# A change to a kernel

A Trainium2 kernel in raw Bass. Each change is traced through the code before it is run; then its result is given, and at the end why.

## The inputs

From the reference program:

~~~python
kernel_name = 'mk_seq_preln_d1_jaxref_r8_e99c20'
~~~

The reference program's inputs, by name, type and shape:

~~~text
L0_attn_hidden_size: float32 [2, 1024, 512]
L0_attn_Wq_c: float32 [192, 512]
L0_attn_bq_c: float32 [192]
L0_attn_Wq_up: float32 [6144, 192]
L0_attn_bq_up: float32 [6144]
L0_attn_Wkv_c: float32 [128, 512]
L0_attn_bkv_c: float32 [128]
L0_attn_Wkv_up: float32 [8192, 64]
L0_attn_bkv_up: float32 [8192]
L0_attn_Wo: float32 [512, 128]
L0_attn_bo: float32 [512]
L0_ffn_k0: bool [512, 512]
L0_ffn_s0: float32 []
L0_ffn_k1: bool [512, 512]
L0_ffn_s1: float32 []
L0_ffn_k2: bool [512, 512]
L0_ffn_s2: float32 []
~~~

## The kernel

This version passes the check below. Parts that the changes do not touch are left out, as marked.

~~~python
from contextlib import ExitStack
import numpy as np
import concourse.bass as bass
from concourse import mybir
F32 = mybir.dt.float32
F32R = mybir.dt.float32r
F16 = mybir.dt.float16
U8 = mybir.dt.uint8
I32 = mybir.dt.int32
ACT = mybir.ActivationFunctionType
ALU = mybir.AluOpType
AX = mybir.AxisListType
ds = bass.ds
P = 128
NH = 32
NOPE, ROPE, VH = 128, 64, 128
QHEAD = NOPE + ROPE
QL, KVL = 192, 64
QB = QL - P
HID = 512
KT = HID // P
BATCH, SEQ = 2, 1024
TOK = BATCH * SEQ
TT = TOK // P
BLK = 512
NB = TOK // BLK
UN = BLK // P
# ... lines 28 to 38 left out
HG = 4
LIFT = float(12 * np.log(2.0))
NORM_MAX = 23.0
TINY = 1e-30
def f32(ap):
    return ap.bitcast(F32)
def prepare(nc, dram, keep):
    with ExitStack() as ctx:
        sb = lambda n, s, d=F32: ctx.enter_context(nc.sbuf_tensor(n, s, d))
        ps = lambda n: ctx.enter_context(nc.psum_tensor(n, [P, 512], F32))
        sem = lambda n: ctx.enter_context(nc.semaphore(n))
        raw = [sb(f"raw{i}", [P, HG, R_N]) for i in range(2)]
        full = sb("w_full", [P, HG, 2, P])
        split = [sb(f"w_split{i}", [P, HG, 3, P], F32R) for i in range(2)]
        wcA, wcB, bqk, bqr = (sb(n, [P, NH]) for n in ("wcA", "wcB", "bqk", "bqr"))
        wcAH, wcAL, wcBHL = (sb(n, [P, NH], F32R) for n in ("wcAH", "wcAL", "wcBHL"))
        scales = sb("scales", [P, HG, 2, ROPE])
        x_all = sb("x_all", [P, TT, HID])
        xn, xnH, xnL = keep["x0"], keep["w0"], sb("xnL", [P, KT, BLK], F32R)
        cT = xn[0:NH].rearrange("p t d -> p (t d)")
        wl = sb("w_latent", [P, KT, 3 * P])
        wlH, wlL = sb("w_latentH", [P, KT, 3 * P], F32R), sb("w_latentL", [P, KT, 3 * P], F32R)
# ... lines 61 to 67 stand in the diff
        std, rstd = sb("std", [P, UN]), sb("rstd", [P, UN])
        eps, ones, spare, bsum = (sb(n, [P, 1]) for n in ("eps", "ones", "spare_p", "bqk_sum"))
        kvf, qaf, qbf = sb("kvf", [P, BLK]), sb("qaf", [P, BLK]), sb("qbf", [P, BLK])
        psA, psB, psC = ps("psA"), ps("psB"), ps("psC")
        psT = [ps("psT0"), ps("psT1")]
        psN = ps("psN")
        psE, psF = ps("psE"), ps("psF")
        raw_in = [sem(f"raw_in{i}") for i in range(2)]
        split_out = [sem(f"split_out{i}") for i in range(2)]
        x_half = sem("x_half")
        bias_in, w_in, x_in, absorbed, emptied, rope_done, half_done, split_done, const = (
            sem(n) for n in ("bias_in", "w_in", "x_in", "absorbed", "emptied", "rope_done", "half_done", "split_done", "const"))
        stats, std_done, rstd_done, xn_ready, xn_used, xnH_ready, xnL_ready, wlH_ready, wlL_ready = (
            sem(n) for n in ("stats_p", "std_done", "rstd_done", "xn_ready", "xn_used", "xnH_ready", "xnL_ready",
                             "wlH_ready", "wlL_ready"))
        proj_done, proj_out, latent_low, n_done, n_high, n_out = (
# ... lines 84 to 91 stand in the diff
        W = 66
        B0 = UN * KVL
        REACH, TERM, TOP = 3, 6, 7
        vA = psE[:, 0:HG * W].rearrange("p (h c) -> p h c", c=W)
        vB = psF[:, 0:HG * W].rearrange("p (h c) -> p h c", c=W)
        ident = keep["ident"]
        block = ctx.enter_context(nc.Block())
        def turns(eng, head, turn):
            head(0)
            with eng.Fori(0, NB - 1) as n:
                turn(n, n + 1)
            turn(NB - 1, None)
        @block.gpsimd
        def _(pool):
            for free in (emptied, proj_out, latent_low, n_out, split_done, xn_used, xnL_ready, xnL_ready, *split_out):
                pool.sem_inc(free, 1)
            nc.gpsimd.memset(ident[:], 0.0).then_inc(const, 1)
            nc.gpsimd.memset(ones[:], 1.0).then_inc(const, 1)
# ... lines 110 to 117 stand in the diff
            nc.gpsimd.tensor_tensor(wlL[:], wl[:], f32(wlH[:]), ALU.subtract).then_inc(wlL_ready, 1)
            def scale_rope(n, i):
                pool.wait_ge(raw_in[i], 16 * n + 16)
                pool.wait_ge(split_done, 2 * n + i + 1)
                nc.gpsimd.tensor_tensor(full[:, :, :, KVL:P], raw[i][:, :, R_QR:R_N].rearrange("p h (s c) -> p h s c", s=2),
                                        scales[:], ALU.mult).then_inc(rope_done, 1)
            def low_latents(n, which):
                tok = ds(n * BLK, BLK)
                for j in which:
                    src, rows, part = ((kvf, P, "kvT"), (qaf, P, "qa"), (qbf, P, "qb"))[j]
                    pool.wait_ge(proj_out, 3 * n + j + 2)
# ... lines 129 to 134 stand in the diff
                scale_rope(n, 1)
            scale_rope(NB - 1, 0)
            low_latents(NB - 1, (0,))
            scale_rope(NB - 1, 1)
            low_latents(NB - 1, (1, 2))
        @block.sync
        def _(sp):
            def load(g, i):
                sp.dma_start(raw[i][:], dram["raw"][g].rearrange("p (h c) -> p h c", h=HG)).then_inc(raw_in[i], 16)
# ... lines 144 to 147 left out
            def store(g, i):
                sp.dma_start(dram["weff"][g].rearrange("h p c -> p h c"),
                             f32(split[i][:].rearrange("p h t c -> p h (t c)"))).then_inc(split_out[i], 16)
# ... lines 151 to 153 left out
            sp.dma_start(wl[:], dram["wlT"].rearrange("(k p) c -> p k c", p=P)).then_inc(w_in, 16)
# ... lines 155 to 161 left out
            with sp.Fori(0, groups // 2 - 1) as g2:
                for i in range(2):
                    sp.wait_ge(half_done, 4 * g2 + 2 * i + 1)
                    load(2 * g2 + i + 2, i)
                    sp.wait_ge(split_done, 2 * g2 + i + 2)
                    store(2 * g2 + i, i)
            for i in range(2):
                sp.wait_ge(split_done, groups + i)
                store(groups - 2 + i, i)
            for i in range(2):
                sp.wait_ge(split_out[i], 16 * (groups // 2) + 1)
# ... lines 173 to 176 left out
        def _(pe):
            mm = nc.tensor.matmul
            def turned(n, tiles):
                for t in tiles:
                    pe.wait_ge(xnL_ready, UN * n + t + 1)
                    pe.wait_ge(xn_ready, UN * n + t + 1)
                    for k in range(KT):
                        last = nc.tensor.transpose(psT[t % 2][:, k * P:(k + 1) * P], xn[:, t, k * P:(k + 1) * P], ident[:])
                    last.then_inc(xn_used, 1)
            def project(n, which):
# ... lines 187 to 189 left out
                for j in which:
                    out, c = (psA, psB, psC)[j], slice(j * P, (j + 1) * P)
# ... lines 192 to 196 left out
            def absorb(n, i):
                pe.wait_ge(raw_in[i], 16 * n + 16)
                pe.wait_ge(emptied, 2 * n + i + 1)
                for h in range(HG):
                    right = raw[i][:, h, R_WK:R_WK + W]
                    mm(vA[:, h, :], raw[i][:, h, 0:P], right, start=True, stop=True)
# ... lines 203 to 209 stand in the diff
                    last = mm(psN[:, B0:B0 + 1], wabs[:, k, 0:P], ones[:], start=(k == 0), stop=(k == KT - 1))
                last.then_inc(bound_done, 1)
                pe.wait_ge(wlL_ready, 1)
            def turn_back(n):
# ... lines 214 to 216 left out
            def turn(n, nxt):
                if nxt is None:
                    project(n, (0,))
                    pe.wait_ge(wabs_ready, 3)
                    for c in (1, 2):
                        for k in range(KT):
                            last = mm(psT[0][:, c - 1:c], wabs[:, k, c * P:(c + 1) * P], ones[:], start=(k == 0),
                                      stop=(k == KT - 1))
                    last.then_inc(qbound_done, 1)
# ... lines 226 to 235 left out
                if nxt is not None:
                    turned(nxt, (2, 3))
                turn_back(n)
                if nxt is not None:
# ... lines 240 to 245 stand in the diff
                tok, out = slice(n * BLK, (n + 1) * BLK), banks[n][0:NH, :]
                pe.wait_ge(latent_low, 3 * n + 4)
                mm(out, wcAH[:], keep["qaH"][:, tok], start=True, stop=False)
                mm(out, wcAH[:], keep["qaL"][:, tok], start=False, stop=False)
# ... lines 250 to 252 left out
                if n == 1:
                    pe.wait_ge(q_step, REACH)
                    pe.wait_ge(n_out, NB + 1)
                    mm(psN[:, B0 + 1:B0 + 2], ones_all[:], reach[:, 0:1], start=True, stop=True).then_inc(reach_done, 1)
                if n == 2:
                    pe.wait_ge(q_step, TERM)
                    pe.wait_ge(proj_out, 3 * NB)
                    mm(psB[0:1, 0:P], term[:], ident[:], start=True, stop=True).then_inc(term_turned, 1)
            pe.wait_ge(q_step, TOP)
            mm(psN[:, B0 + 2:B0 + 3], ones_all[0:1, :], top[0:1, :], start=True, stop=True).then_inc(top_spread, 1)
            for n in range(NB):
                pe.wait_ge(cT_out, n + 1)
                for t in range(UN * n, UN * (n + 1)):
                    last = nc.tensor.transpose(psA[:, t * NH:(t + 1) * NH], cT[:, t * P:(t + 1) * P], ident[0:NH, 0:NH])
            last.then_inc(c_done, 1)
        @block.scalar
        def _(act):
            def deviation(n):
                act.wait_ge(stats, 2 * UN * n + 2 * UN)
                nc.scalar.activation(std[:], mv[:, :, 1], ACT.Sqrt, bias=eps[:]).then_inc(std_done, 1)
            def read_turned(n, tiles):
                for t in tiles:
                    act.wait_ge(xn_used, UN * n + t + 2)
                    nc.scalar.activation(xnH[:, :, t * P:(t + 1) * P], psT[t % 2][:].rearrange("p (k c) -> p k c", k=KT),
                                         ACT.Copy).then_inc(xnH_ready, 1)
            def read_absorbed(n, i):
                g = 2 * n + i
                act.wait_ge(absorbed, g + 1)
                act.wait_ge(split_done, g + 1)
                heads = ds(g * HG, HG)
                nc.scalar.activation(full[:, :, 0, 0:KVL], vA[:, :, 0:KVL], ACT.Copy, scale=SCALE)
                nc.scalar.activation(full[0:QB, :, 1, 0:KVL], vB[0:QB, :, 0:KVL], ACT.Copy, scale=SCALE)
                nc.scalar.activation(wcA[:, heads], vA[:, :, KVL], ACT.Copy, scale=SCALE)
                nc.scalar.activation(wcB[0:QB, heads], vB[0:QB, :, KVL], ACT.Copy, scale=SCALE)
# ... lines 287 to 300 stand in the diff
                    out, src, hi = ((kvf, psA, "kvTH"), (qaf, psB, "qaH"), (qbf, psC, "qbH"))[j]
                    act.wait_ge(proj_done, 3 * n + j + 1)
                    if j == 0:
                        act.wait_ge(k_scaled, 1)
                    factor, bias = (scale[:, 0:1], kbias[:, 0:1]) if j == 0 else (1.0, pb[:, j:j + 1])
                    nc.scalar.activation(out[:], src[:], ACT.Identity, bias=bias, scale=factor)
                    nc.scalar.activation(keep[hi][:, tok], src[:], ACT.Identity, bias=bias, scale=factor).then_inc(proj_out, 1)
            def turn(n, nxt):
                if nxt is not None:
                    deviation(nxt)
                act.wait_ge(n_out, n + 1)
                act.wait_ge(latent_low, 3 * n + 1)
                if nxt is not None:
# ... lines 314 to 331 stand in the diff
                                     bias=bsum[0:NH, :]).then_inc(cT_out, 1)
        @block.vector
        def _(dve):
            v = nc.vector
            def norm(n):
                rows = lambda t: x_all[:, ds(UN * n + t, 1), :].rearrange("p o d -> p (o d)")
                dve.wait_ge(x_half if isinstance(n, int) else x_in, 16 * n + 16)
                v.memset(spare[:], 0.0)
                for t in range(UN):
                    if t == 2 and isinstance(n, int):
# ... lines 342 to 351 left out
                for t in range(UN):
                    v.tensor_scalar(xn[:, t, :], rows(t), mv[:, t, 0:1], rstd[:, t:t + 1],
                                    ALU.subtract, ALU.mult).then_inc(xn_ready, 1)
            def low_turned(n, tiles):
                for t in tiles:
                    dve.wait_ge(xnH_ready, UN * n + t + 1)
                    at = (slice(None), slice(None), slice(t * P, (t + 1) * P))
                    v.tensor_tensor(xnL[at], psT[t % 2][:].rearrange("p (k c) -> p k c", k=KT), f32(xnH[at]),
                                    ALU.subtract).then_inc(xnL_ready, 1)
            def split_absorbed(n, i):
                g = 2 * n + i
                heads = ds(g * HG, HG)
                dve.wait_ge(raw_in[i], 16 * n + 16)
                v.scalar_tensor_tensor(out=bqk[:, heads], in0=raw[i][:, :, R_BK], scalar=SCALE,
                                       in1=raw[i][:, :, R_BQ], op0=ALU.mult, op1=ALU.mult)
# ... lines 367 to 375 stand in the diff
                v.tensor_tensor(low, full[:, :, 0, :], f32(high), ALU.subtract)
                dve.wait_ge(half_done, 2 * g + 2)
                v.tensor_tensor(split[i][QB:P, :, 2, :], full[0:QB, :, 1, :], f32(split[i][0:QB, :, 2, :]),
                                ALU.subtract).then_inc(split_done, 1)
            def scales_of_latents():
                dve.wait_ge(bound_done, 1)
                dve.wait_ge(wabs_ready, 2)
                v.scalar_tensor_tensor(out=bound[:, 0:1], in0=psN[:, B0:B0 + 1], scalar=NORM_MAX, in1=pbabs[:, 0:1],
                                       op0=ALU.mult, op1=ALU.add).then_inc(bound_out, 1)
                dve.wait_ge(bound_out, 1)
                v.tensor_scalar(bound[:, 0:1], bound[:, 0:1], TINY, None, ALU.max).then_inc(bound_out, 1)
                dve.wait_ge(bound_out, 2)
                v.tensor_scalar(power[:].bitcast(I32), bound[:, 0:1].bitcast(I32), 0x7F800000, None,
                                ALU.bitwise_and).then_inc(power_out, 1)
                dve.wait_ge(power_out, 1)
                v.reciprocal(scale[:], power[:]).then_inc(scale_out, 1)
                v.tensor_scalar(kinv[:], power[:], 2.0 ** -14, None, ALU.mult)
                v.tensor_scalar(keep["inv"][0:KVL, :], power[0:KVL, :], 2.0 ** -14, None, ALU.mult)
                v.tensor_scalar(keep["inv"][KVL:P, :], power[0:KVL, :], 2.0 ** -14, None, ALU.mult)
                dve.wait_ge(scale_out, 1)
                v.tensor_scalar(scale[:], scale[:], 2.0 ** 14, None, ALU.mult).then_inc(scale_out, 1)
# ... lines 397 to 411 stand in the diff
                v.tensor_scalar(keep["beff"][KVL:P, :], bqr[KVL:P, :], SCALE, None, ALU.mult).then_inc(q_step, 1)
                dve.wait_ge(q_step, 4)
                v.reduce_max(btop[:], keep["beff"][:], AX.X, apply_absolute_value=True).then_inc(q_step, 1)
                dve.wait_ge(q_step, 5)
                dve.wait_ge(reach_done, 1)
                v.scalar_tensor_tensor(out=term[:], in0=psN[:, B0 + 1:B0 + 2], scalar=btop[:, 0:1], in1=kinv[:],
                                       op0=ALU.add, op1=ALU.mult).then_inc(q_step, 1)
                dve.wait_ge(term_turned, 1)
                v.reduce_max(top[0:1, :], psB[0:1, 0:P], AX.X).then_inc(q_step, 1)
                dve.wait_ge(top_spread, 1)
                v.tensor_scalar(qpower[:], psN[:, B0 + 2:B0 + 3], TINY, None, ALU.max).then_inc(q_step, 1)
                dve.wait_ge(q_step, 8)
                v.tensor_scalar(qpower[:].bitcast(I32), qpower[:].bitcast(I32), 0x7F800000, None,
                                ALU.bitwise_and).then_inc(q_step, 1)
                dve.wait_ge(q_step, 9)
                v.tensor_scalar(keep["unscale"][:], qpower[:], 2.0 ** -14, None, ALU.mult).then_inc(q_step, 1)
                dve.wait_ge(q_step, 10)
                v.reciprocal(qpower[:], keep["unscale"][:]).then_inc(q_step, 1)
                dve.wait_ge(q_step, 11)
                v.tensor_tensor(keep["qscale"][:], qpower[:], kinv[:], ALU.mult).then_inc(q_step, 1)
                dve.wait_ge(q_step, 12)
                v.tensor_scalar(keep["beff"][:], keep["beff"][:], keep["qscale"][:, 0:1], None, ALU.mult)
# ... lines 434 to 437 left out
            def turn(n, nxt):
# ... lines 439 to 441 left out
                    low_turned(nxt, (0, 1))
                split_absorbed(n, 0)
                if nxt is not None:
# ... lines 445 to 451 stand in the diff
                    dve.wait_ge(wc_high, 2)
                    v.tensor_tensor(wcAL[:], wcA[:], f32(wcAH[:]), ALU.subtract)
                    v.tensor_tensor(wcBHL[QB:P, :], wcB[0:QB, :], f32(wcBHL[0:QB, :]), ALU.subtract).then_inc(wc_ready, 1)
                dve.wait_ge(n_done, n + 1)
                four = psN[:, 0:UN * KVL].rearrange("p (u c) -> p u c", u=UN)
                kvn = keep["kvn"][:, ds(UN * n, UN), :]
                v.tensor_copy(kvn[:, :, 0:KVL], four).then_inc(n_high, 1)
# ... lines 459 to 470 stand in the diff
    with ExitStack() as ctx:
        sb = lambda n, s, d=F32: ctx.enter_context(nc.sbuf_tensor(n, s, d))
        sem = lambda n: ctx.enter_context(nc.semaphore(n))
# ... lines 474 to 477 left out
        qef = [sb(f"qef{i}", [P, BLK]) for i in range(2)]
# ... lines 479 to 481 left out
        PTH = [sb(f"PTH{i}", [P, KEYT, BLK], F16) for i in range(2)]
        PTL = [sb(f"PTL{i}", [P, KEYT, BLK], F16) for i in range(2)]
        wvs = sb("wv_scaled", [P, VH])
# ... lines 485 to 491 stand in the diff
        X = ctx.enter_context(nc.psum_tensor("X", [P, 2, BLK], F32))
        O = ctx.enter_context(nc.psum_tensor("O", [P, BLK], F32))
        V = ctx.enter_context(nc.psum_tensor("V", [P, BLK], F32))
        wv_in = [sem(f"wv_in{i}") for i in range(2)]
        row_in = [sem(f"row_in{i}") for i in range(2)]
# ... lines 497 to 507 stand in the diff
        def steps(eng, body, after=2):
            for b in range(NB):
                for h in (0, 1):
                    body(b * NH + h, b, h, h)
                with eng.Fori(1, NH // 2 - 1) as pair:
                    for par in range(2):
                        body(b * NH + 2 * pair + par, b, 2 * pair + par, par)
                for h in (NH - 2, NH - 1):
                    body(b * NH + h, b, h, h % 2)
            for g in range(NG, NG + after):
                body(g, NB, g - NG, g % 2)
        def exists(g):
            return not isinstance(g, int) or 0 <= g < NG
        def turns(g, par):
            return g // 2 + 1 if isinstance(g, int) else (g - par) // 2 + 1
        @block.sync
        def _(sp):
            def load(g, weights, par):
                sp.wait_ge(q_filled, g - 1)
                sp.dma_start(f32(weff[par][:].rearrange("p t c -> p (t c)")), weights).then_inc(weff_in[par], 16)
            two_on = dram["weff_h"][2:NH]
# ... lines 529 to 535 left out
            def body(g, b, h, par):
                if exists(g + 2):
                    load(g + 2, two_on[h] if not isinstance(g, int) else dram["weff_h"][(h + 2) % NH], par)
                if exists(g - 1):
                    last = 1 - par
                    sp.wait_ge(recip_ready, g)
                    sp.dma_start(dram["row"][last].rearrange("(p u) -> p u", u=UN),
                                 recip[:, last * UN:(last + 1) * UN]).then_inc(recip_out, 16)
# ... lines 544 to 547 left out
        def _(pool):
            copied = sem("wv_copied")
# ... lines 550 to 552 left out
            nc.gpsimd.tensor_scalar(unit[:], unit[:], keep["inv"][:], None, ALU.mult).then_inc(ones_set, 1)
            pool.wait_ge(ones_set, 3)
            def ahead(b):
                row, row2 = keep["row"], keep["row2"]
                if b == 1:
# ... lines 558 to 563 left out
                    nc.gpsimd.tensor_scalar(row2[:, :, 0], row[:], 2.0, None, ALU.mult)
                    nc.gpsimd.tensor_scalar(row2[:, :, 1], row[:], -1.0, None, ALU.mult)
                if b == 2:
                    pool.wait_ge(ffn_in, 16 * 9)
                    nc.gpsimd.tensor_scalar(keep["w0"][:], keep["flags"][:, 0], 2.0, -1.0, ALU.mult, ALU.add)
                if b == 3:
                    for t in range(UN):
# ... lines 571 to 577 stand in the diff
                if isinstance(h, int) and h == 1 and 0 < b < NB:
                    pool.wait_ge(wv_split, g - 1)
                    pool.wait_ge(onorm_low, g - 2)
                    ahead(b)
                if exists(g):
                    if not isinstance(g, int) or g >= 2:
                        pool.wait_ge(wv_split, g - 1)
                    pool.dma_start(wv[par][:], dram["wv"][h]).then_inc(wv_in[par], 16)
                if exists(g - 1):
                    i = 1 - par
                    if not isinstance(g, int) or g >= 3:
                        pool.wait_ge(wv_done, g - 2)
                    pool.wait_ge(wv_in[i], 16 * turns(g - 1, i))
                    nc.gpsimd.tensor_tensor(wvH[i][:], wv[i][:], unit[:], ALU.mult).then_inc(copied, 1)
                    nc.gpsimd.tensor_tensor(wvs[:], wv[i][:], unit[:], ALU.mult).then_inc(copied, 1)
                    nc.gpsimd.tensor_tensor(wvHL[i][0:KVL, :], wv[i][0:KVL, :], unit[0:KVL, :], ALU.mult)
                    pool.wait_ge(copied, 2 * g)
                    nc.gpsimd.tensor_tensor(wvHL[i][KVL:P, :], wvs[KVL:P, :], f32(wvH[i][KVL:P, :]),
                                            ALU.subtract).then_inc(wv_split, 1)
                if exists(g - 2):
                    if not isinstance(g, int) or exists(g - 1):
                        pool.wait_ge(wv_split, g)
                    pool.wait_ge(row_in[par], 16 * turns(g - 2, par))
                    pool.wait_ge(o_out, g - 1)
# ... lines 602 to 605 left out
                    nc.gpsimd.tensor_tensor(turned(onormH[:]), turned(osum[:]), row, ALU.mult).then_inc(onorm_high, 1)
                    nc.gpsimd.tensor_tensor(turned(onorm[0:KVL, :]), turned(osum[0:KVL, :]), row[0:KVL],
                                            ALU.mult).then_inc(onorm_high, 1)
                    pool.wait_ge(onorm_high, 2 * g - 2)
                    nc.gpsimd.tensor_tensor(turned(onormLH[KVL:P, :]), turned(osum[0:KVL, :]), row[0:KVL],
                                            ALU.mult).then_inc(onorm_ready, 1)
                    pool.wait_ge(onorm_ready, g - 1)
                    nc.gpsimd.tensor_tensor(onormLH[0:KVL, :], onorm[0:KVL, :], f32(onormH[0:KVL, :]),
                                            ALU.subtract).then_inc(onorm_low, 1)
# ... lines 615 to 620 left out
        def _(pe):
            mm = nc.tensor.matmul
            def project_queries(nxt, b, i):
# ... lines 624 to 630 left out
                mm(O[:], w[:, 2, :], keep["qbL"][:, tok], start=False, stop=True).then_inc(q_filled, 1)
# ... lines 632 to 639 left out
            def body(g, b, h, par):
                on, one, two = exists(g), exists(g - 1), exists(g - 2)
                batch = ((g - 1) // NH if isinstance(g, int) else b) // 2
                def scores(u):
                    if u == 0:
                        pe.wait_ge(q_low, g + 1)
# ... lines 646 to 658 left out
                def pv_low():
                    for kt in range(KEYT):
                        half = slice(kt % 2 * KVL, (kt % 2 + 1) * KVL)
                        ins = mm(O[half, :], keep["kvn"][:, batch * KEYT + kt, 0:KVL], PTL[1 - par][:, kt, :],
                                 start=False, stop=(kt >= KEYT - 2))
                    ins.then_inc(pv_done, 1)
                def next_queries():
                    if not isinstance(g, int) or g >= 2:
                        pe.wait_ge(o_out, g - 1)
                    project_queries(g + 1, (g + 1) // NH if isinstance(g, int) else b, 1 - par)
                for u in range(UN):
                    if (one, on)[u // 2]:
# ... lines 671 to 673 left out
                    if on:
                        scores(u)
                    if u == 0 and on and exists(g + 1):
                        next_queries()
                    if u == 1 and isinstance(g, int) and g == NG:
                        pe.wait_ge(vsum_out, 1)
                        pe.wait_ge(ffn_in, 16 * 9)
                        for t in range(UN):
                            mm(projection[t], keep["vsum"][:, t * P:(t + 1) * P], keep["wo"][:],
# ... lines 683 to 689 stand in the diff
                        pv_high(4, 5)
                    if u == 2 and one:
                        pv_high(5, KEYT)
                    if u == 2 and two:
# ... lines 694 to 696 left out
                        mm(V[:], wvH[par][:], onormH[:], start=False, stop=False)
                        mm(V[:], wvHL[par][:], onormLH[:], start=False, stop=isinstance(h, int) and h == 1).then_inc(wv_done, 1)
# ... lines 699 to 701 left out
                if isinstance(h, int) and h == 1 and on:
# ... lines 703 to 710 left out
        def _(act):
            def high(g, k, unit, p):
                act.wait_ge(x_filled, event(g, k))
                part = 4 * (k % 2)
                nc.scalar.activation(PTH[p][:, part:part + 4, unit * P:(unit + 1) * P],
                                     X[:, k % 2, :].rearrange("p (k c) -> p k c", k=4), ACT.Copy).then_inc(high_out, 1)
# ... lines 717 to 723 stand in the diff
                on, one, two = exists(g), exists(g - 1), exists(g - 2)
                def exp(head, u, i):
                    col = i * UN + u
                    act.wait_ge(shift_ready, 4 * head + u + 1)
                    nc.scalar.activation(prob[u][:], S[:, u % 2, :], ACT.Exp, bias=shift[:, col:col + 1],
                                         scale=keep["unscale"][:, 0:1],
                                         accum_out=rs[:, col:col + 1]).then_inc(probs_ready, 1)
                for u in range(UN):
                    if u == 0 and two:
                        if not isinstance(g, int) or g >= 3:
                            act.wait_ge(onorm_ready, g - 2)
                        act.wait_ge(pv_done, g - 1)
                        nc.scalar.activation(osum[:], O[:], ACT.Copy).then_inc(o_out, 1)
                    if u == 1 and on and exists(g + 1):
                        high_q(g + 1, h + 1 if not isinstance(g, int) else (h + 1) % NH, 1 - par)
                    if (one, on)[u // 2]:
                        high(g, 2 * u, (u + 2) % UN, (1 - par, par)[u // 2])
                        high(g, 2 * u + 1, (u + 2) % UN, (1 - par, par)[u // 2])
                    if u == 0 and one:
                        exp(g - 1, 3, 1 - par)
                    if u > 0 and on:
                        exp(g, u - 1, par)
                if isinstance(g, int) and g == NG + 1:
                    act.wait_ge(row_ready, 1)
                    act.wait_ge(stats0, 2 * UN)
                    nc.scalar.activation(keep["std0"][:], keep["mv0"][:, :, 1], ACT.Sqrt,
                                         bias=keep["eps4"][:]).then_inc(std0_done, 1)
            steps(act, body)
        @block.vector
        def _(dve):
            v = nc.vector
            def low(g, k, unit, p):
                dve.wait_ge(high_out, event(g, k))
                part = 4 * (k % 2)
# ... lines 758 to 763 stand in the diff
                    col = par * UN + u
                    dve.wait_ge(scores_ready, 4 * g + u + 1)
                    v.reduce_max(mx[:, col:col + 1], S[:, u % 2, :], AX.X).then_inc(max_ready, 1)
# ... lines 767 to 778 stand in the diff
                        if not isinstance(g, int) or g >= 3:
                            dve.wait_ge(recip_out, 16 * (g - 2))
# ... lines 781 to 786 stand in the diff
                            dve.wait_ge(projected0, t + 1)
                            v.tensor_tensor(keep["x0"][:, t, :], projection[t], keep["x0"][:, t, :], ALU.add).then_inc(summed0, 1)
                    if u == 2 and isinstance(g, int) and g == NG + 1:
                        dve.wait_ge(summed0, UN)
                        for t in range(UN):
                            v.bn_stats(keep["st0"][:, t, :], keep["x0"][:, t, :]).then_inc(stats0, 1)
                        dve.wait_ge(stats0, UN)
                        for t in range(UN):
                            v.bn_aggr(keep["mv0"][:, t, :], keep["st0"][:, t, :]).then_inc(stats0, 1)
                    if u == 3 and isinstance(h, int) and h == 1 and b:
                        dve.wait_ge(wv_done, b * NH)
                        v.tensor_copy(keep["vsum"][:, (b - 1) * BLK:b * BLK], V[:]).then_inc(vsum_out, 1)
                    if (one, on)[u // 2]:
                        low(g, 2 * u, (u + 2) % UN, (1 - par, par)[u // 2])
                        low(g, 2 * u + 1, (u + 2) % UN, (1 - par, par)[u // 2])
                    if on:
                        maximum(u)
                        negated(u)
                if isinstance(g, int) and g == NG + 1:
                    dve.wait_ge(std0_done, 1)
                    v.reciprocal(keep["rstd0"][:], keep["std0"][:])
            steps(dve, body)
def feed_forward(nc, dram, keep):
    with ExitStack() as ctx:
        sb = lambda n, s, d=F32: ctx.enter_context(nc.sbuf_tensor(n, s, d))
        ps = lambda n: ctx.enter_context(nc.psum_tensor(n, [P, 512], F32))
        sem = lambda n: ctx.enter_context(nc.semaphore(n))
# ... lines 814 to 825 left out
        x_in = [sem(f"x1_in{n}") for n in range(NB)]
# ... lines 827 to 829 left out
        (vs_ready, projected, turned, layers_done, const, w_ready, x_bo, summed, stats, std_done,
         rstd_done, normed, high_in, split_in, relu_done, split_h, y_done, stored, x0_moved) = (sem(n) for n in names)
# ... lines 832 to 839 left out
        def _(sp):
# ... lines 841 to 843 left out
            with sp.Fori(0, NB - 1) as n:
                sp.wait_ge(y_done, UN * n + 2 * UN)
                sp.dma_start(dram["out"][ds(n * BLK, BLK), :].rearrange("(t p) d -> p t d", p=P), y[:]).then_inc(stored, 16)
            for t in range(UN):
                sp.wait_ge(y_done, UN * NB + t + 1)
                sp.dma_start(dram["out"][(UN * (NB - 1) + t) * P:(UN * (NB - 1) + t + 1) * P, :], y[:, t, :]).then_inc(stored, 16)
            sp.wait_ge(stored, 16 * (NB - 1 + UN) + 1)
        @block.gpsimd
        def _(pool):
            pool.sem_inc(stored, 1)
            pool.sem_inc(y_done, UN)
            for ready, count in ((vs_ready, 1), (projected, UN), (summed, UN), (stats, 2 * UN), (std_done, 1), (rstd_done, 1)):
                pool.sem_inc(ready, count)
# ... lines 857 to 910 left out
        def _(act):
            def copy_sum(n):
                nc.scalar.activation(vs[:], keep["vsum"][:, ds(n * BLK, BLK)], ACT.Copy).then_inc(vs_ready, 1)
            def deviation(n):
                act.wait_ge(stats, 2 * UN * n + 2 * UN)
                nc.scalar.activation(std[:], mv[:, :, 1], ACT.Sqrt, bias=eps[:]).then_inc(std_done, 1)
# ... lines 917 to 920 left out
            def relu(n, layer):
                for m in range(KT):
# ... lines 923 to 927 left out
                    nc.scalar.activation(aH[layer + 1][:, m, :], L[m][:], ACT.Relu,
                                         scale=sc2[:, layer:layer + 1]).then_inc(relu_done, 1)
            def head(n):
                nc.scalar.activation(x1[:, 0:UN, :], x0[:], ACT.Copy).then_inc(x0_moved, 1)
                high(n)
                act.wait_ge(const, 1)
# ... lines 934 to 945 left out
        def _(dve):
            v = nc.vector
            v.tensor_scalar(sc2[:], sc[:], 2.0, None, ALU.mult).then_inc(const, 1)
            def norm(n):
                dve.wait_ge(x_bo, n)
                for t in range(UN):
                    row_t = x1[:, ds(UN * n + t, 1), :].rearrange("p o d -> p (o d)")
                    dve.wait_ge(projected, UN * n + t + 1)
                    v.tensor_tensor(row_t, C[t][:], row_t, ALU.add).then_inc(summed, 1)
                dve.wait_ge(summed, UN * n + UN)
                v.memset(spare[:], 0.0)
                for t in range(UN):
                    v.bn_stats(st[:, t, :], x1[:, ds(UN * n + t, 1), :].rearrange("p o d -> p (o d)")).then_inc(stats, 1)
# ... lines 959 to 965 left out
                for t in range(UN):
                    v.tensor_scalar(xn2[:, t, :], x1[:, ds(UN * n + t, 1), :].rearrange("p o d -> p (o d)"),
                                    mv[:, t, 0:1], rstd[:, t:t + 1], ALU.subtract, ALU.mult).then_inc(normed, 1)
            def low(n):
                for k in range(KT):
                    dve.wait_ge(high_in, KT * n + k + 1)
                    v.tensor_tensor(aL[0][:, k, :], C[k][:], f32(aH[0][:, k, :]), ALU.subtract).then_inc(split_in, 1)
            def split(n, layer):
                for m in range(KT):
                    dve.wait_ge(relu_done, 2 * KT * n + layer * KT + m + 1)
                    v.tensor_tensor(aL[layer + 1][:, m, :], hf[m % 2][:], f32(aH[layer + 1][:, m, :]),
                                    ALU.subtract).then_inc(split_h, 1)
            def head(n):
                for t in range(UN):
                    v.tensor_scalar(xn2[:, t, :], x0[:, t, :], keep["mv0"][:, t, 0:1], keep["rstd0"][:, t:t + 1],
                                    ALU.subtract, ALU.mult).then_inc(normed, 1)
                low(n)
                dve.wait_ge(x0_moved, 1)
            def tail(n, nxt):
# ... lines 985 to 991 left out
                for t in range(UN):
                    dve.wait_ge(layers_done, 3 * KT * n + 2 * KT + t + 1)
                    v.scalar_tensor_tensor(out=y[:, t, :], in0=L[t][:], scalar=sc[:, 2:3],
                                           in1=x1[:, ds(UN * n + t, 1), :].rearrange("p o d -> p (o d)"),
                                           op0=ALU.mult, op1=ALU.add).then_inc(y_done, 1)
            turns(dve, head, tail)
def layer(nc, dram):
    with ExitStack() as ctx:
        sb = lambda c, n, s, d=F32: c.enter_context(nc.sbuf_tensor(n, s, d))
        keep = {"ident": sb(ctx, "ident", [P, P]), "vsum": sb(ctx, "vsum", [P, TOK])}
# ... lines 1002 to 1009 left out
        with ExitStack() as inner:
            keep |= {
                "weff": [sb(inner, f"weff{i}", [P, 3, P], F32R) for i in range(2)],
                "weff_in": [inner.enter_context(nc.semaphore(f"weff_in{i}")) for i in range(2)],
                "beff": sb(inner, "beff", [P, NH]), "c_all": sb(inner, "c_all", [P, NG * UN]),
                "c_lift": sb(inner, "c_lift", [P, NG * UN]),
# ... lines 1016 to 1063 left out
~~~

## The check

Each version is built for the chip and then run in the instruction-level simulator with its race detector on. The run must end, and the outputs must be finite and agree with the reference within bounds. A version can fail by a data race, a semaphore race, a deadlock, NaN or inf, wrong values, a read of memory that it has not written, or a refusal by the build. The simulator fills memory that was never written with NaN and refuses most reads of bytes that still belong to an earlier tile.

## Change 1, to the kernel above

~~~diff
--- before.py
+++ after.py
@@ -61,7 +61,8 @@
         pb, pbabs = sb("proj_bias", [P, 3]), sb("proj_bias_abs", [P, 3])
         wabs, bound = sb("w_abs", [P, KT, 3 * P]), sb("latent_bound", [P, 3])
         power, scale, kbias, kinv = (sb(n, [P, 1]) for n in ("kv_power", "kv_scale", "kv_bias", "kv_inverse"))
-        wmax, wtop, reach = sb("w_max", [P, NH // HG, 2]), sb("w_top", [P, 2]), sb("q_reach", [P, 2])
+        wsum, rooted, root, reach = (sb(n, s) for n, s in (("w_squares", [P, 2, 1 + NH // HG]), ("root_of", [P, 4]), ("roots", [P, 4]), ("q_reach", [P, 2])))
+        junk = sb("squares", [P, HG, P])
         btop, term, top, qpower = (sb(n, [P, 1]) for n in ("beff_top", "term_bound", "term_top", "q_power"))
         ones_all = sb("ones_all", [P, P])
         st, mv = sb("st", [P, UN, 6]), sb("mv", [P, UN, 2])
@@ -84,8 +85,9 @@
             sem(n) for n in ("proj_done", "proj_out", "latent_low", "n_done", "n_high", "n_out"))
         wabs_ready, bound_done, bound_out, power_out, scale_out, k_scaled = (
             sem(n) for n in ("wabs_ready", "bound_done", "bound_out", "power_out", "scale_out", "k_scaled"))
-        qbound_done, q_step, reach_done, term_turned, top_spread = (
-            sem(n) for n in ("qbound_done", "q_step", "reach_done", "term_turned", "top_spread"))
+        qbound_done, q_step, reach_done, term_turned, top_spread, squared, wsum_clear, roots_out, c_ready = (
+            sem(n) for n in ("qbound_done", "q_step", "reach_done", "term_turned", "top_spread", "squared", "wsum_clear",
+                             "roots_out", "c_ready"))
         wc_high, wc_ready, bsum_done, bsum_out, cT_done, cT_out, c_done = (
             sem(n) for n in ("wc_high", "wc_ready", "bsum_done", "bsum_out", "cT_done", "cT_out", "c_done"))
         groups = NH // HG
@@ -110,8 +112,8 @@
             nc.gpsimd.memset(eps[:], EPS).then_inc(const, 1)
             nc.gpsimd.memset(scales[:], SCALE).then_inc(const, 1)
             nc.gpsimd.memset(ones_all[:], 1.0).then_inc(const, 1)
-            nc.gpsimd.memset(wmax[:], 0.0).then_inc(const, 1)
-            pool.wait_ge(const, 6)
+            pool.sem_inc(squared, 1)
+            pool.wait_ge(const, 5)
             nc.gpsimd.affine_select(out=ident[:], in_=ident[:], compare_op=ALU.not_equal, fill=1.0, base=0,
                                     pattern=[[-1, P]], channel_multiplier=1).then_inc(const, 1)
             pool.wait_ge(wlH_ready, 1)
@@ -129,6 +131,9 @@
                     high = keep[part + "H"][0:rows, tok]
                     nc.gpsimd.tensor_tensor(keep[part + "L"][0:rows, tok], src[0:rows, :], high if j == 0 else f32(high),
                                             ALU.subtract).then_inc(latent_low, 1)
+            nc.gpsimd.memset(wsum[:], 0.0).then_inc(wsum_clear, 1)
+            nc.gpsimd.memset(f32(split[1][:, :, 0, :]), 0.0).then_inc(wsum_clear, 1)
+            nc.gpsimd.memset(f32(split[1][0:QB, :, 2, :]), 0.0).then_inc(wsum_clear, 1)
             with pool.Fori(0, NB - 1) as n:
                 scale_rope(n, 0)
                 low_latents(n, range(3))
@@ -203,7 +208,7 @@
                     last = mm(vB[:, h, :], raw[i][:, h, P:R_BK], right, start=True, stop=True)
                 last.then_inc(absorbed, 1)
             def head(n):
-                pe.wait_ge(const, 7)
+                pe.wait_ge(const, 6)
                 turned(n, range(UN))
                 pe.wait_ge(wabs_ready, 1)
                 for k in range(KT):
@@ -240,6 +245,7 @@
                     absorb(n, 1)
             turns(pe, head, turn)
             pe.wait_ge(wc_ready, 1)
+            pe.wait_ge(q_step, 1)
             mm(psA[0:NH, 0:1], bqk[:], ones[:], start=True, stop=True).then_inc(bsum_done, 1)
             banks = (psT[0], psT[1], psE, psF)
             for n in range(NB):
@@ -287,14 +293,20 @@
                 nc.scalar.activation(keep["beff"][0:KVL, heads], vB[QB:P, :, KVL + 1], ACT.Copy,
                                      scale=SCALE).then_inc(emptied, 1)
             def head(n):
-                act.wait_ge(const, 6)
+                act.wait_ge(const, 5)
                 deviation(n)
                 act.wait_ge(w_in, 32)
                 nc.scalar.activation(wlH[:], wl[:], ACT.Copy).then_inc(wlH_ready, 1)
                 nc.scalar.activation(wabs[:, :, 0:P], wl[:, :, 0:P], ACT.Abs).then_inc(wabs_ready, 1)
                 nc.scalar.activation(pbabs[:], pb[:], ACT.Abs).then_inc(wabs_ready, 1)
                 read_turned(n, range(UN))
-                nc.scalar.activation(wabs[:, :, P:3 * P], wl[:, :, P:3 * P], ACT.Abs).then_inc(wabs_ready, 1)
+                nc.scalar.activation(wabs[:, :, P:3 * P], wl[:, :, P:3 * P], ACT.Square).then_inc(wabs_ready, 1)
+                act.wait_ge(wsum_clear, 3)
+            def squares(g, i):
+                act.wait_ge(split_done, g + 2)
+                nc.scalar.activation(junk[:], f32(split[i][:, :, 0, :]), ACT.Square, accum_out=wsum[:, 0, ds(g + 1, 1)])
+                nc.scalar.activation(junk[0:QB], f32(split[i][0:QB, :, 2, :]), ACT.Square,
+                                     accum_out=wsum[0:QB, 1, ds(g + 1, 1)]).then_inc(squared, 1)
             def read_projected(n, which):
                 tok = ds(n * BLK, BLK)
                 for j in which:
@@ -314,18 +326,25 @@
                     read_projected(n, range(3))
                     read_turned(nxt, (0, 1))
                     read_absorbed(n, 0)
+                    squares(2 * n - 1, 1)
                     read_turned(nxt, (2, 3))
                     read_absorbed(n, 1)
+                    squares(2 * n, 0)
                 else:
                     read_projected(n, (0,))
                     read_absorbed(n, 0)
+                    squares(2 * n - 1, 1)
                     read_projected(n, (1,))
                     read_absorbed(n, 1)
+                    squares(2 * n, 0)
                     read_projected(n, (2,))
+                    squares(2 * n + 1, 1)
             turns(act, head, turn)
             act.wait_ge(bsum_done, 1)
             nc.scalar.activation(bsum[0:NH, :], psA[0:NH, 0:1], ACT.Copy).then_inc(bsum_out, 1)
             act.wait_ge(bsum_out, 1)
+            act.wait_ge(q_step, 2)
+            nc.scalar.activation(root[:], rooted[:], ACT.Sqrt).then_inc(roots_out, 1)
             for n, out in enumerate((psT[0], psT[1], psE, psF)):
                 act.wait_ge(cT_done, n + 1)
                 nc.scalar.activation(cT[:, n * BLK:(n + 1) * BLK], out[0:NH, :], ACT.Identity,
@@ -367,9 +386,8 @@
                 dve.wait_ge(rope_done, g + 1)
                 dve.wait_ge(emptied, g + 2)
                 dve.wait_ge(split_out[i], 16 * n + 1)
+                dve.wait_ge(squared, g + 1)
                 high, low = split[i][:, :, 0, :], split[i][:, :, 1, :]
-                v.reduce_max(wmax[:, ds(g, 1), 0], full[:, :, 0, :], AX.XY, apply_absolute_value=True)
-                v.reduce_max(wmax[0:QB, ds(g, 1), 1], full[0:QB, :, 1, :], AX.XY, apply_absolute_value=True)
                 v.tensor_copy(high, full[:, :, 0, :]).then_inc(half_done, 1)
                 v.tensor_copy(split[i][0:QB, :, 2, :], full[0:QB, :, 1, :]).then_inc(half_done, 1)
                 dve.wait_ge(half_done, 2 * g + 1)
@@ -397,15 +415,15 @@
                 dve.wait_ge(scale_out, 2)
                 v.tensor_scalar(kbias[:], pb[:, 0:1], scale[:, 0:1], None, ALU.mult).then_inc(k_scaled, 1)
             def reach_of_queries():
-                dve.wait_ge(qbound_done, 1)
-                v.scalar_tensor_tensor(out=bound[:, 1:3], in0=psT[0][:, 0:2], scalar=NORM_MAX, in1=pbabs[:, 1:3],
-                                       op0=ALU.mult, op1=ALU.add).then_inc(q_step, 1)
-                dve.wait_ge(split_done, groups + 1)
-                v.reduce_max(wtop[:], wmax[:].rearrange("p g s -> p s g"), AX.X).then_inc(q_step, 1)
-                dve.wait_ge(q_step, 2)
-                v.tensor_tensor(reach[:, 1:2], wtop[:, 1:2], bound[:, 2:3], ALU.mult).then_inc(scale_out, 1)
+                dve.wait_ge(squared, groups + 2)
+                v.reduce_max(rooted[:, 2:4], wsum[:], AX.X).then_inc(q_step, 1)
+                dve.wait_ge(roots_out, 1)
+                v.scalar_tensor_tensor(out=bound[:, 1:3], in0=root[:, 0:2], scalar=NORM_MAX, in1=pbabs[:, 1:3],
+                                       op0=ALU.mult, op1=ALU.add).then_inc(scale_out, 1)
                 dve.wait_ge(scale_out, 3)
-                v.scalar_tensor_tensor(out=reach[:, 0:1], in0=wtop[:, 0:1], scalar=bound[:, 1:2], in1=reach[:, 1:2],
+                v.tensor_tensor(reach[:, 1:2], root[:, 3:4], bound[:, 2:3], ALU.mult).then_inc(scale_out, 1)
+                dve.wait_ge(scale_out, 4)
+                v.scalar_tensor_tensor(out=reach[:, 0:1], in0=root[:, 2:3], scalar=bound[:, 1:2], in1=reach[:, 1:2],
                                        op0=ALU.mult, op1=ALU.add).then_inc(q_step, 1)
             def scale_of_queries():
                 dve.wait_ge(bias_in, 16)
@@ -445,7 +463,8 @@
                     low_turned(nxt, (2, 3))
                 split_absorbed(n, 1)
                 if nxt is None:
-                    reach_of_queries()
+                    dve.wait_ge(qbound_done, 1)
+                    v.tensor_copy(rooted[:, 0:2], psT[0][:, 0:2]).then_inc(q_step, 1)
                     dve.wait_ge(emptied, groups + 1)
                     v.tensor_copy(wcAH[:], wcA[:]).then_inc(wc_high, 1)
                     v.tensor_copy(wcBHL[0:QB, :], wcB[0:QB, :]).then_inc(wc_high, 1)
@@ -459,12 +478,14 @@
                 dve.wait_ge(n_high, n + 1)
                 v.tensor_tensor(kvn[:, :, KVL:P], four, kvn[:, :, 0:KVL], ALU.subtract).then_inc(n_out, 1)
             turns(dve, head, turn)
+            reach_of_queries()
             scale_of_queries()
             dve.wait_ge(c_done, 1)
             v.tensor_copy(keep["c_all"][:].rearrange("p (n h u) -> p n u h", n=NB, h=NH),
-                          psA[:].rearrange("p (n u h) -> p n u h", n=NB, h=NH))
-            v.tensor_scalar(keep["c_lift"][:].rearrange("p (n h u) -> p n u h", n=NB, h=NH),
-                            psA[:].rearrange("p (n u h) -> p n u h", n=NB, h=NH), LIFT, None, ALU.add)
+                          psA[:].rearrange("p (n u h) -> p n u h", n=NB, h=NH)).then_inc(c_ready, 1)
+            dve.wait_ge(c_ready, 1)
+            v.scalar_tensor_tensor(out=keep["c_lift"][:], in0=keep["c_all"][:], scalar=LIFT, in1=keep["c_all"][:],
+                                   op0=ALU.add, op1=ALU.subtract)
 def event(g, k):
     return 8 * g + k - 3
 def attention(nc, dram, keep):
@@ -485,7 +506,7 @@
         onorm, onormH, onormLH = sb("onorm", [P, BLK]), sb("onormH", [P, BLK], F32R), sb("onormLH", [P, BLK], F32R)
         osum = sb("osum", [P, BLK])
         recip_row = [sb(f"recip_row{i}", [P, BLK]) for i in range(2)]
-        mx, top, shift, rs, recip = (sb(n, [P, 2 * UN]) for n in ("mx", "top", "shift", "rs", "recip"))
+        mx, shift, rs, recip = (sb(n, [P, 2 * UN]) for n in ("mx", "shift", "rs", "recip"))
         bv, ones = sb("bv", [NH, VH]), sb("ones_row", [NH, BLK])
         unit = sb("unit_tile", [P, VH])
         S = ctx.enter_context(nc.psum_tensor("S", [P, 2, SEQ], F32))
@@ -497,11 +518,11 @@
         names = ("bv_in", "ones_set", "scores_ready", "max_ready", "shift_ready", "probs_ready", "x_filled",
                  "high_out", "low_out", "recip_ready", "recip_out", "pv_done", "onorm_ready", "wv_done", "vsum_out",
                  "wv_split", "onorm_high", "onorm_low", "ffn_in", "row_ready", "bo_added", "projected0", "summed0",
-                 "stats0", "std0_done", "q_filled", "q_high", "q_low", "o_out", "top_ready")
+                 "stats0", "std0_done", "q_filled", "q_high", "q_copied", "q_low", "o_out")
         (bv_in, ones_set, scores_ready, max_ready, shift_ready, probs_ready, x_filled, high_out, low_out,
          recip_ready, recip_out, pv_done, onorm_ready, wv_done, vsum_out,
          wv_split, onorm_high, onorm_low, ffn_in, row_ready, bo_added, projected0, summed0,
-         stats0, std0_done, q_filled, q_high, q_low, o_out, top_ready) = (sem(n) for n in names)
+         stats0, std0_done, q_filled, q_high, q_copied, q_low, o_out) = (sem(n) for n in names)
         ident = keep["ident"]
         projection = [S[:, t // 2, (t % 2) * BLK:(t % 2 + 1) * BLK] for t in range(UN)]
         block = ctx.enter_context(nc.Block())
@@ -571,7 +592,7 @@
                         last = nc.gpsimd.tensor_tensor(keep["x0"][:, t, :], keep["x0"][:, t, :], keep["bo"][:], ALU.add)
                     last.then_inc(bo_added, 1)
             def low_q(nxt, i):
-                pool.wait_ge(q_high, nxt + 1)
+                pool.wait_ge(q_copied, nxt + 1)
                 nc.gpsimd.tensor_tensor(qeL[i][:], qef[i][:], qeH[i][:], ALU.subtract).then_inc(q_low, 1)
             low_q(0, 0)
             def body(g, b, h, par):
@@ -683,7 +704,7 @@
                                start=True, stop=True).then_inc(projected0, 1)
                     if u == 1 and one:
                         if exists(g + 1) and on:
-                            pe.wait_ge(q_high, g + 2)
+                            pe.wait_ge(q_copied, g + 2)
                         pe.wait_ge(high_out, event(g, 2))
                         pv_high(0, 4)
                         pe.wait_ge(high_out, event(g, 3))
@@ -717,7 +738,6 @@
             def high_q(nxt, h, i):
                 act.wait_ge(q_filled, nxt + 1)
                 bias, factor = keep["beff"][:, ds(h, 1)], keep["qscale"][:, 0:1]
-                nc.scalar.activation(qef[i][:], O[:], ACT.Identity, bias=bias, scale=factor)
                 nc.scalar.activation(qeH[i][:], O[:], ACT.Identity, bias=bias, scale=factor).then_inc(q_high, 1)
             high_q(0, 0, 0)
             def body(g, b, h, par):
@@ -758,6 +778,12 @@
                 at = (slice(None), slice(part, part + 4), slice(unit * P, (unit + 1) * P))
                 v.tensor_tensor(PTL[p][at], X[:, k % 2, :].rearrange("p (k c) -> p k c", k=4), PTH[p][at],
                                 ALU.subtract).then_inc(low_out, 1)
+            def copy_q(nxt, h, i):
+                dve.wait_ge(q_filled, nxt + 1)
+                dve.wait_ge(q_high, nxt + 1)
+                v.tensor_scalar(qef[i][:], O[:], keep["qscale"][:, 0:1], keep["beff"][:, ds(h, 1)],
+                                ALU.mult, ALU.add).then_inc(q_copied, 1)
+            copy_q(0, 0, 0)
             def body(g, b, h, par):
                 on, one, two = exists(g), exists(g - 1), exists(g - 2)
                 def maximum(u):
@@ -767,12 +793,10 @@
                 def negated(u):
                     col = par * UN + u
                     at = ds((b * NH + h) * UN + u, 1)
-                    bias, lifted = keep["c_all"][:, at], keep["c_lift"][:, at]
                     dve.wait_ge(max_ready, 4 * g + u + 1)
-                    v.scalar_tensor_tensor(out=top[:, col:col + 1], in0=mx[:, col:col + 1], scalar=keep["unscale"][:, 0:1],
-                                           in1=bias, op0=ALU.mult, op1=ALU.add).then_inc(top_ready, 1)
-                    dve.wait_ge(top_ready, 4 * g + u + 1)
-                    v.tensor_tensor(shift[:, col:col + 1], lifted, top[:, col:col + 1], ALU.subtract).then_inc(shift_ready, 1)
+                    v.scalar_tensor_tensor(out=shift[:, col:col + 1], in0=mx[:, col:col + 1], scalar=keep["unscale"][:, 0:1],
+                                           in1=keep["c_lift"][:, at], op0=ALU.mult, op1=ALU.subtract,
+                                           reverse1=True).then_inc(shift_ready, 1)
                 for u in range(UN):
                     if u == 1 and one:
                         dve.wait_ge(probs_ready, 4 * g)
@@ -781,6 +805,8 @@
                             dve.wait_ge(onorm_ready, g - 2)
                         v.reciprocal(recip[:, (1 - par) * UN:(2 - par) * UN],
                                      rs[:, (1 - par) * UN:(2 - par) * UN]).then_inc(recip_ready, 1)
+                    if u == 1 and on and exists(g + 1):
+                        copy_q(g + 1, h + 1 if not isinstance(g, int) else (h + 1) % NH, 1 - par)
                     if u == 2 and isinstance(g, int) and g == NG:
                         dve.wait_ge(bo_added, 1)
                         for t in range(UN):
~~~

### Trace

1. The hunks, in the diff's order.
 - SBUF: `wmax`, `wtop` go. `wsum` [P,2,9], `rooted` and `root` [P,4], and `junk` [P,4,128] (2 KiB a partition) come.
 - Semaphores `squared`, `wsum_clear`, `roots_out`, `c_ready` are added.
 - Pool: one `const` memset fewer, `sem_inc(squared, 1)`, three memsets on `wsum_clear`.
 - PE: `const` 7→6, and a wait on `q_step` 1.
 - ACT: `const` 6→5, `Square` into `wabs`, `squares()`, and a `Sqrt` from `rooted` to `root`.
 - DVE: `reduce_max` on `full` replaced by a `squared` wait, `rooted` copy, `reach_of_queries` moved after the turns, `c_lift` derived from `c_all`.
 - Attention: `top` and `top_ready` go. `qef` is written by DVE in `copy_q` on `q_copied`. Pool and PE wait on `q_copied`. `negated` becomes one instruction with `reverse1=True`.

2. `const`. The memsets are ident, ones, eps, scales and ones_all, which makes 5; `affine_select` makes 6. ACT waits for 5 and PE for 6, and both values are reached. Besides Pool's own `pool.wait_ge(const, 5)`, the printed lines hold no other `const` wait in `prepare`.

3. `squares` indices. NB=4, so the loop has n=0..2 with g=-1,0,1,2,3,4, and the last turn (n=3) has g=5,6,7. Column g+1 runs 0..8 and `wsum` has 9. Buffer i is 1 for odd g (and -1) and 0 for even, which matches the split parity.

4. Does g=-1 read unwritten bytes? It waits for `split_done` 1, which Pool's initial increment gives, and reads `split[1]` planes 0 and 2 (rows 0:64). Pool zeroes exactly those, and ACT's `act.wait_ge(wsum_clear, 3)` stands at the end of its head. `wsum` rows 64:128 of plane 1 also come from the memset. Every byte has a writer.

5. Overwriting `split`. After squares(g), `squared` is g+3, counting Pool's 1. DVE for group g waits for g+1, which is squares(g-2), the last reader of that buffer. g=0 is met by Pool's 1; g=1 needs 2, so it follows the dummy read and the memsets behind it. g=7 needs 8, which is squares(5). Could ACT's increment stand in for Pool's? No: ACT's first follows `wsum_clear` 3, and Pool issues those memsets after its `sem_inc`.

6. Cycle in the turns? In turn n, squares(2n-1) needs `split_done` 2n+1, already demanded by read_absorbed(n,0). squares(2n) needs 2n+2, already demanded by read_absorbed(n,1). DVE's g=2n+1 needs `squared` 2n+2, from ACT's squares(2n-1), which lies before read_absorbed(n,1). In the last turn squares(7) needs `split_done` 9. DVE gets there with ACT's `emptied`, `squared` 8, and Pool's rope, which needs only `low_latents(NB-1,(0,))`. All of that is issued earlier on ACT, so no cycle forms.

7. `junk` is written twice in a row on ACT and nobody reads it. ACT's queue is strict FIFO by the Trainium skill's TensorE page, but it does not say how a race detector treats back-to-back writes. The two writes carry no value that is consumed, and `accum_out` goes to separate columns. The semaphore sits on the later ACT instruction, so DVE's wait covers both accumulator outputs.

8. Tail. DVE copies `psT[0][:,0:2]` after `qbound_done`, giving `q_step` 1. PE waits for 1 before the last phase rewrites psT[0]. `reach_of_queries` waits for `squared` 10 (squares(7) gives 7+3), and `reduce_max` of [P,2,9] along X gives [P,2] and `q_step` 2. ACT takes the root after `bsum_done`, itself needing `wc_ready` from DVE's finished last turn. `roots_out` releases DVE, then `scale_out` goes 3 and 4 (2 before) and `q_step` 3. REACH=3 still matches, and the later 4..12 are unshifted. PE's block n=1 waits for `q_step` 3, which needs nothing from PE beyond the bias sum. It terminates.

9. Are the bounds valid? The column L2 norm times 23 bounds the latent by Cauchy, since a normalised row has norm at most sqrt(512)=22.63. The 23/22.63 slack covers sqrt error and rounding. `root[:,2:4]`, the root of a sum of squares over 4×128 entries, is at least the largest magnitude in the group. That term is up to 22.6 times looser, while moving from L1 to L2 over 512 inputs tightens by about 18 for spread-out weights. The fp16 scale therefore stays near where it was and overflow is excluded. Zero columns give sqrt(0)=0, and TINY stays as a floor.

10. `c_lift` is now (c+LIFT)-c, about LIFT. The old shift was (c+LIFT)-(m·u+c), which is LIFT-m·u. The new one is in1-(mx·unscale) if `reverse1` swaps the second operation, as its name says; the Trainium skill does not say. Rounding in LIFT is common to a query row and cancels in the softmax. `c_ready` separates the write of `c_all` from its read, and `mx` is still guarded by `max_ready`.

11. `copy_q` and bank O. DVE waits for `q_filled` and `q_high`, so ACT's read of O is over and two engines do not meet in the bank. Who overwrites O next? At g≥1, u=1, `pv_high` is behind `q_copied` g+2. At g=0, projection of head 1 follows scores(0), which waits for `q_low` 1, and Pool's `low_q` follows `q_copied` 1. At g=1 the same holds with 2. At g=NG-1 no query is projected, and scores has already waited for `q_low`.

12. `qef` reuse. copy_q(g+1) writes the buffer that low_q(g-1) read. `q_filled` g+2 comes after PE's scores(0) of g, which needs `q_low` g+1. The old reader has finished.

13. Deadlock in attention? DVE at g, u=1 first does the reciprocal: `probs_ready` 4g is exp(g-1,3), issued by ACT at its u=0 ahead of high_q. `recip_out` 16(g-2) and `onorm_ready` g-2 come from earlier bodies, needing at most `q_copied` g+1, given in DVE body g-1. Then `q_filled` g+2 comes from PE at u=0, after `o_out` g-1 from ACT at u=0. PE's u=1 wait on `q_copied` is then met. The place of `low_q` in Pool's body is unprinted, but either end fits these counts.

14. Operands. The DVE read has one PSUM tensor and two fp32 pointer scalars, with an SBUF output. GpSimd's memsets touch only SBUF. ds(h+1) stays at most NH-2 in the loop, and (h+1)%NH serves the edges. The total SBUF space cannot be formed; growth is about 2 KiB in `prepare`.

15. Weighing. No fault was found. The riskiest new access is DVE's read of O between ACT's read and PE's overwrite, closed by `dve.wait_ge(q_high, nxt + 1)` and `pe.wait_ge(q_copied, g + 2)`. Left over are `reverse1`, the space, and the adjacent `junk` writes. The version is expected to pass.

Verdict before the run: it passes the check (chance of passing: 82 in 100).

### Result

The version failed with a data race.

~~~text
RaceCondition: Single-core race (core 0)
WRITE(squares) without proper synchronization with prior op WRITE(squares) which is Activation instruction #24, but this WRITE is only synchronized with Activation instructions through #10.
Prior Instruction I-598 : ACT Activation out=[dt.float32@squares_set:[[512, 128], [1, 512]], dt.float32@w_squares_set:R[Activation_tmp_596][[18, 128], [1, 1]]] in=[dt.float32@w_split1_set:[[1536, 128], [384, 4], [1, 128]], 0, 1, 0] func=ActivationFunctionType.Square 
Current Instruction I-605 : ACT Activation out=[dt.float32@squares_set:[[512, 64], [1, 512]], dt.float32@w_squares_set:R[Activation_tmp_603][[18, 64], [1, 1]]] in=[dt.float32@w_split1_set+256:[[1536, 64], [384, 4], [1, 128]], 0, 1, 0] func=ActivationFunctionType.Square  update:S[squared]++1
~~~

## Trying a fix

Prior instruction I-598, ACT #24, is the first `ACT.Square` of `squares`: it writes all of `junk` (`squares_set`, 128 partitions by 512) from `w_split1`. I-605 writes its first 64 partitions, and ACT has waited only for its own work through #10. Step 7 took queue order to be enough; the check does not order overlapping writes by it. The `junk[0:QB]` line of the change set this off. The same slip lies between calls: `split_done` g+2 goes back through DVE's wait for `squared` g+1 to `squares(g - 2)`, not to `squares(g - 1)`. A repair must order both pairs. Before `squares(g)`, `squared` stands at g+2 with Pool's 1; a new count on the first Square stands at g+2 after it. Waits cost no SBUF, unlike more scratch tiles.

~~~diff
--- before.py
+++ after.py
@@ -86,7 +86,7 @@
         wabs_ready, bound_done, bound_out, power_out, scale_out, k_scaled = (
             sem(n) for n in ("wabs_ready", "bound_done", "bound_out", "power_out", "scale_out", "k_scaled"))
-        qbound_done, q_step, reach_done, term_turned, top_spread, squared, wsum_clear, roots_out, c_ready = (
+        qbound_done, q_step, reach_done, term_turned, top_spread, squared, wsum_clear, roots_out, c_ready, high_squared = (
             sem(n) for n in ("qbound_done", "q_step", "reach_done", "term_turned", "top_spread", "squared", "wsum_clear",
-                             "roots_out", "c_ready"))
+                             "roots_out", "c_ready", "high_squared"))
         wc_high, wc_ready, bsum_done, bsum_out, cT_done, cT_out, c_done = (
             sem(n) for n in ("wc_high", "wc_ready", "bsum_done", "bsum_out", "cT_done", "cT_out", "c_done"))
@@ -305,5 +305,8 @@
             def squares(g, i):
                 act.wait_ge(split_done, g + 2)
-                nc.scalar.activation(junk[:], f32(split[i][:, :, 0, :]), ACT.Square, accum_out=wsum[:, 0, ds(g + 1, 1)])
+                act.wait_ge(squared, g + 2)
+                nc.scalar.activation(junk[:], f32(split[i][:, :, 0, :]), ACT.Square,
+                                     accum_out=wsum[:, 0, ds(g + 1, 1)]).then_inc(high_squared, 1)
+                act.wait_ge(high_squared, g + 2)
                 nc.scalar.activation(junk[0:QB], f32(split[i][0:QB, :, 2, :]), ACT.Square,
                                      accum_out=wsum[0:QB, 1, ds(g + 1, 1)]).then_inc(squared, 1)
~~~

Each write of `junk` now follows the completion of the one before. At g=-1 the waits ask for Pool's 1 and for the first Square's 1; at g=7 for 9 and 9, all raised by Pool or by earlier ACT instructions, so no cycle forms. Other `squared` counts are unchanged, and no SBUF is added, only one semaphore. The remaining risk is a later fault that this one hid, in the tail, in `reverse1` or in attention's bank O. Chance of passing: 80 in 100.

The patched version passed the check.

The run confirms that the patched version passes the check; it was not run on a chip. The patch cures the reported pair: `act.wait_ge(high_squared, g + 2)` orders the second write behind the first. It gives up the overlap of adjacent Squares. `act.wait_ge(squared, g + 2)` closes the reuse between calls, which the printed waits leave open, but neither wait was run alone. Nothing else of the change is given up.

## Why change 1 failed

The rule that decides the case comes from the message: issue order on ACT does not order two writes of the same bytes, so a wait or an explicit drain must cover the completion of the first. Before the change no such pair stood here: the bounds came from DVE's `reduce_max` into `wmax`, and there was no scratch tile to rewrite.

On a chip this pair does no harm by the code: nobody reads `junk`, so either order of landing leaves the same outputs. The `accum_out` columns are different bytes, and the message does not complain of them. No chip run exists.

The trace in hindsight. Step 7 went wrong. It saw that "`junk` is written twice in a row on ACT and nobody reads it", then closed because "The two writes carry no value that is consumed". The check fails a version on a data race, whether or not the value is used. The step raised the race detector's view of back-to-back writes and did not follow the doubt up, although the overlapping bytes, the missing `then_inc` on the first Square and the absent wait were all printed. The kernel itself waits on its own engine before rewriting bytes: Pool's `pool.wait_ge(const, 5)` precedes the `affine_select` that rewrites `ident`.

Step 7 also looked only inside one call. Reuse by the next call had no printed wait either; the patched version orders it as well. The counts in steps 2 to 6 and 8 hold for the failing version. Step 8 is loose on one point: `wc_ready` does not mark a finished last turn, since DVE raises it before that turn's `dve.wait_ge(n_done, n + 1)` and the copies into `kvn`. The ordering it argues for does not depend on that. Step 15 listed the adjacent `junk` writes as left over but still forecast a pass.

To carry over. When a change adds a throwaway output on ACT, DVE or Pool, check each rewrite of that scratch for a wait or an explicit drain that covers the earlier write's completion, directly or through a chain of waits, inside one call and between calls; that nobody reads it does not satisfy this race check.
